# A change to a kernel

A Trainium2 kernel in raw Bass. Each change is traced through the code before it is run; then its result is given, and at the end why.

## The inputs

From the reference program:

~~~python
kernel_name = 'mk_decoder_postln_d1_seqx_r4_22a567'
~~~

The reference program's inputs, by name, type and shape:

~~~text
x: float32 [4, 512, 512]
itok_BxS_13_99985: int32 [4, 512]
ctx_2048: float32 [4, 512, 512]
L0_attn_w_attn: float32 [512, 1536]
L0_attn_b_attn: float32 [1536]
L0_attn_w_proj: float32 [512, 512]
L0_attn_b_proj: float32 [512]
L0_ffn_Wr: float32 [512, 8]
L0_ffn_Wg: float32 [8, 512, 352]
L0_ffn_Wu: float32 [8, 512, 352]
L0_ffn_Wd: float32 [8, 352, 512]
L0_ffn_Sg: float32 [512, 1408]
L0_ffn_Su: float32 [512, 1408]
L0_ffn_Sd: float32 [1408, 512]
L0_ffn_Wsg: float32 [512, 1]
~~~

## The kernel

This version passes the check below. Parts that the changes do not touch are left out, as marked.

~~~python
from contextlib import ExitStack
import numpy as np
import concourse.bass as bass
from concourse import mybir
F32 = mybir.dt.float32
F32R = mybir.dt.float32r
F16 = mybir.dt.float16
BF16 = mybir.dt.bfloat16
I32 = mybir.dt.int32
U32 = mybir.dt.uint32
ALU = mybir.AluOpType
ACT = mybir.ActivationFunctionType
# ... lines 13 to 15 left out
ONE = 1
BELOW_ALL = -1e30
def attention_steps(B, QT, NG):
    def product(kind, *at):
        return [(kind, *at, part) for part in range(3)]
# ... lines 21 to 28 left out
    steps = []
# ... lines 30 to 36 left out
    for s in range(NG):
        b, at = s // 4, s % 4
        fill = []
        if at == 0 and b:
            for i in range(QT):
                fill += product("V", b, i)
        if at == 1:
            turn = [("XT", b + 1, i) for i in range(QT)] if b + 1 < B else []
            out = [product("PR", b - 1, i) for i in range(QT)] if b else [[]] * QT
            fill += turn[:2] + out[0] + out[1] + out[2] + turn[2:] + out[3]
            if b:
                fill += [("LN1", b - 1, i) for i in range(QT)]
        if s == NG - 2:
            fill += [("CW", n) for n in range(5)]
        if s == NG - 1:
            fill += [("CW", n) for n in range(5, 9)]
# ... lines 53 to 62 stand in the diff
                steps += [("M", s)]
        if not head:
            steps += p1[:2] + [("M", s)]
            p1 = p1[2:]
        else:
            p1 = p1[4:]
        if s:
            for n, j in enumerate(order):
                steps += [("PV", s - 1, j)] + p1[n:n + 1] + p2[n:n + 1]
                if n == 1 and at == 3 and b:
                    steps += [("LZ", b)]
            p1, p2 = p1[4:], p2[4:]
        p2 = [x for pair in zip(p1, p2) for x in pair] + p2[len(p1):]
        keep = 0 if len(fill) > 4 or s == NG - 1 else 3
        left = p2[len(p2) - keep:]
        p2 = p2[:len(p2) - keep]
# ... lines 79 to 95 stand in the diff
    steps += [("PV", NG - 1, j) for j in order] + [("NH", 0), ("CW", 9), ("NH", 1)]
    steps += product("PR", b, 0) + product("PR", b, 1) + [("LN1", b, 0)]
    steps += product("PR", b, 2) + [("LN2", b, 0), ("LN1", b, 1), ("ST", b, 0)]
    steps += product("PR", b, 3) + [("LN1", b, 2), ("LN2", b, 1), ("LN1", b, 3), ("ST", b, 1)]
    for i in (2, 3):
        steps += [("LN2", b, i), ("ST", b, i)]
    steps += [("CW", n) for n in range(10, 16)]
    return steps
def attention_phase(nc, sems, acc, store, ident, powm, pos, table, x, w_attn, b_attn, w_proj, b_proj, tokens, ctx_w, sorted_x1, sorted_x2):
    B, T, C = x.shape
    H, D = 16, 32
    KC = C // P
    QT = T // P
    G = H // 4
    NG = B * G
# ... lines 111 to 115 left out
    NT = B * QT
    NS = table.shape[2]
    steps = attention_steps(B, QT, NG)
# ... lines 119 to 127 left out
    hi_order = {}
    for s in steps:
        if s[0] in ("XT", "CW") or (s[0] in ("Q", "K") and s[-1] == 2):
            hi_order[s[:-1] if s[0] in ("Q", "K") else s] = len(hi_order)
# ... lines 132 to 153 left out
    with ExitStack() as ctx:
        def sb(name, shape, dt):
            return ctx.enter_context(nc.sbuf_tensor(f"attn_{name}", shape, dt))
        def sem(name):
            return sems.enter_context(nc.semaphore(f"attn_{name}"))
# ... lines 159 to 220 left out
        w_in = [sem(f"w_in{n}") for n in range(4)]
        wp_in = sem("wp_in")
        z_rest_in = sem("z_rest_in")
        w_hi_done = sem("w_hi_done")
        w_lo_done = sem("w_lo_done")
        bqk_in = sem("bqk_in")
        bias_in = sem("bias_in")
        cw_in = [sem("cw_in2"), sem("cw_in3")]
        x_ready = [sem("x_ready0"), sem("x_ready1")]
        z_in = sem("z_in")
        x0_in = [x_ready[0], x_ready[1], z_rest_in, z_rest_in]
        zb_done = sem("zb_done")
        sh_full = [sem("sh_full0"), sem("sh_full1")]
        sh_free = [sem("sh_free0"), sem("sh_free1")]
        hi_done = sem("hi_done")
        stack_in = sem("stack_in")
        s_full = sem("s_full")
        max_done = sem("max_done")
        e_full = sem("e_full")
        exp_done = sem("exp_done")
        mask_done = sem("mask_done")
# ... lines 242 to 245 left out
        yl_done = sem("yl_done")
        zsum_done = sem("zsum_done")
        stats_done = sem("stats_done")
        mv_done = sem("mv_done")
        veps_done = sem("veps_done")
        rstd_done = sem("rstd_done")
        x1_done = sem("x1_done")
        x1_out = sem("x1_out")
        cw_rows = [x_in[:, 0, :], x_in[:, 1, :], zero[:], bv[:]]
        def cw_landed(n):
            return (x_ready[n % 4], 16 * (2 * (B - 1) + 2 + n // 4)) if n % 4 < 2 else (cw_in[n % 4 - 2], 16 * (n // 4 + 1))
        block = ctx.enter_context(nc.Block())
        @block.sync
        def _(sp):
            def load_x(b, i):
                if b > 1:
                    was = ("XT", b - 1, i + 2)
                    sp.wait_ge(sh_full[bank_of[was]], use_of[was] + 1)
                sp.dma_start(x_in[:, i % 2, :], x[b, i * P:(i + 1) * P, :]).then_inc(x_ready[i % 2], 16)
            for n in range(2):
                sp.dma_start(raw[0][:, 2 * n:2 * n + 2, :], w_attn[2 * n * P:(2 * n + 2) * P, 0:C].rearrange("(k p) n -> p k n", p=P)).then_inc(w_in[n], 16)
# ... lines 267 to 272 stand in the diff
            sp.dma_start(bp[:], b_proj.partition_broadcast(P)).then_inc(bias_in, 16)
            sp.wait_ge(w_lo_done, 2)
            sp.dma_start(p_f[:, 0:4, :], w_proj.rearrange("(k p) n -> p k n", p=P)).then_inc(wp_in, 16)
            pieces = [(rows, done, n, min(n + 3, rows.shape[0] // P))
                      for rows, done in ((sorted_x1, clear1_done), (sorted_x2, clear2_done))
                      for n in range(0, rows.shape[0] // P, 3)]
            n_clear1, n_clear2 = (sum(piece[1] is done for piece in pieces) for done in (clear1_done, clear2_done))
# ... lines 280 to 283 left out
            def load_cw(n):
# ... lines 285 to 287 left out
                elif n == 3:
                    was = ("V", B - 1, QT - 1)
                    sp.wait_ge(sh_free[bank_of[was]], use_of[was] + 1)
                else:
                    was = ("XT", B - 1, n + 2) if n < 2 else ("CW", n - 4)
# ... lines 293 to 295 left out
            for s in steps:
                if s[0] in ("Q", "K") and s[-1] == 2:
                    qk, g = "QK".index(s[0]), s[1]
                    sp.wait_ge(sh_free[bank_of[s[:2]]], use_of[s[:2]] + 1)
                    if g >= 3 and qk == 0:
                        sp.wait_ge(e_full, UNITS * (g - 2))
                    dst = (qS, kS)[qk][g % 3]
                    parts = (ch_hi, ch_hi, ch_lo) if qk == 0 else (ch_hi, ch_lo, ch_hi)
                    if qk == 1 and g < 2:
# ... lines 305 to 319 stand in the diff
                    load_cw(s[1] + 4)
            sp.wait_ge(x1_out, 16 * QT * B)
        @block.gpsimd
        def _(pool):
            pool.memset(ident[:], 0.0).then_inc(zero_ready, 1)
            pool.wait_ge(zero_ready, 1)
            pool.affine_select(out=ident[:], in_=ident[:], compare_op=ALU.not_equal, fill=1.0, base=0,
# ... lines 327 to 348 left out
            for n, part in enumerate(kS):
                if n:
                    pool.wait_ge(onehot_done, n)
                pool.tensor_copy(part[AUX:AUX + 4, :, :],
                                 onehot[AUX:AUX + 4, :].unsqueeze(2).broadcast_to([4, 4, T])).then_inc(onehot_done, 1)
            pool.wait_ge(onehot_done, 3)
            for s in steps:
                kind = s[0]
                if kind == "P2":
# ... lines 358 to 361 left out
                    at = blocks[:, 0:1, :] if u < 4 else blocks[:, 0:4:3, :] if u < 8 else blocks[:, 0:4:2, :]
                    pool.affine_select(out=at, in_=at, compare_op=ALU.is_ge, fill=drop, base=0,
                                       pattern=[[0, at.shape[1]], [1, P]], channel_multiplier=-1).then_inc(mask_done, 1)
                elif kind == "YH":
                    g = s[1]
                    pool.wait_ge(yh_done, g + 1)
                    pool.tensor_tensor(yT_lo[:, g % 4, :], y_f, yT_hi[:, g % 4, :].bitcast(F32), ALU.subtract).then_inc(yl_done, 1)
                elif kind == "ZB":
                    b = s[1]
                    if b == 0:
                        pool.wait_ge(bias_in, 32)
                        for i in range(QT):
                            pool.wait_ge(x0_in[i], 16)
# ... lines 375 to 384 left out
                elif kind == "ST":
# ... lines 386 to 391 left out
                    pool.indirect_dma_start(out=sorted_x1, out_offset=bass.IndirectOffsetOnAxis(ap=pos[:, t:t + 1], axis=0),
# ... lines 393 to 398 left out
        def _(pe):
# ... lines 400 to 413 left out
                a, c = ((0, 0), (1, 0), (0, 1))[s[-1]]
                for k in range(KC):
                    last = pe.matmul(out, lhs[a](k), rhs[c](k), start=(s[-1] == 0 and k == 0), stop=(s[-1] == 2 and k == KC - 1))
                give(s, last)
            for s in steps:
                kind = s[0]
                if kind == "XT":
                    b, i = s[1:]
                    out = take(s)
                    if b:
                        pe.wait_ge(x_ready[i % 2], 16 * (2 * (b - 1) + i // 2 + 2))
                    else:
                        pe.wait_ge(x0_in[i], 16)
                    rows = x_in[:, i % 2, :] if b else z[:, i, :]
                    for k in range(KC):
                        last = pe.transpose(out[:, k * P:(k + 1) * P], rows[:, k * P:(k + 1) * P], ident[:])
                    give(s, last)
                elif kind == "CW":
                    n = s[1]
                    out = take(s)
                    pe.wait_ge(*cw_landed(n))
# ... lines 435 to 460 left out
                elif kind == "PR":
                    b, i = s[1:3]
                    t0 = i * P
                    if (b, i, s[-1]) == (B - 1, QT // 2, 0):
                        pe.wait_ge(yl_done, 4 * B + 1)
# ... lines 466 to 523 left out
        def _(act):
# ... lines 525 to 527 left out
            for s in steps:
                kind = s[0]
                if s == ("XT", 0, 0):
                    for n in range(2):
                        act.wait_ge(w_in[n], 16)
                        act.copy(w_hi[:, 2 * n:2 * n + 2, 0:C], raw[0][:, 2 * n:2 * n + 2, :]).then_inc(w_hi_done, 1)
                if s == ("Q", 0, 0):
                    for n in (1, 2):
                        act.wait_ge(w_in[n + 1], 16)
                        act.copy(w_hi[:, :, n * C:(n + 1) * C], raw[n]).then_inc(w_hi_done, 1)
                    act.wait_ge(bqk_in, 16)
                if kind == "XT":
                    i = s[2]
                    act.wait_ge(sh_full[bank_of[s]], use_of[s] + 1)
                    act.copy(xT_hi[:, :, i * P:(i + 1) * P], psT[:, bank_of[s], :].rearrange("p (k t) -> p k t", k=KC)).then_inc(hi_done, 1)
                    if s[1] and i < 2:
                        act.dma_start(x_in[:, i, :], x[s[1], (i + 2) * P:(i + 3) * P, :]).then_inc(x_ready[i], 16)
                elif kind == "CW":
                    e, k = s[1] // KC, s[1] % KC
                    act.wait_ge(sh_full[bank_of[s]], use_of[s] + 1)
                    act.copy(cw_hi[:, e, :, k * P:(k + 1) * P],
                             psT[:, bank_of[s], :].rearrange("p (c n) -> p c n", c=KC)).then_inc(hi_done, 1)
                elif kind in ("Q", "K") and s[-1] == 2:
                    g = s[1]
                    qk = "QK".index(kind)
                    act.wait_ge(sh_full[bank_of[s[:2]]], use_of[s[:2]] + 1)
                    if qk == 0 and g:
# ... lines 555 to 563 stand in the diff
                        act.wait_ge(sh_free[bank_of[s[:2]]], use_of[s[:2]] + 1)
                        for i in range(4):
                            act.dma_start(kS[g % 3][D:2 * D, i, :].bitcast(F32),
                                          ch_lo[i * D:(i + 1) * D, 1, :].bitcast(F32)).then_inc(stack_in, 16)
                    if s == ("K", 0, 2):
                        act.wait_ge(wp_in, 16)
                        act.copy(wp_hi[:], p_f[:, 0:4, :]).then_inc(w_hi_done, 1)
# ... lines 571 to 583 left out
                elif kind == "YH":
# ... lines 585 to 589 left out
                    act.copy(yT_hi[:, g % 4, :], y_f).then_inc(yh_done, 1)
                elif kind == "NH":
                    g, at = NG - 1, slice(s[1] * T // 2, (s[1] + 1) * T // 2)
                    act.wait_ge(norm_done, g + s[1] + 1)
                    act.copy(yT_hi[:, g % 4, at], y_f[:, at]).then_inc(yh_done, 1)
        @block.vector
        def _(dve):
# ... lines 597 to 601 left out
            def full(ap, shape, at):
                return ap.unsqueeze(at).broadcast_to(shape)
            for s in steps:
                kind = s[0]
                if s == ("XT", 0, 0):
                    for n in range(2):
                        part = (slice(None), slice(2 * n, 2 * n + 2), slice(0, C))
                        dve.wait_ge(w_hi_done, n + 1)
                        dve.tensor_tensor(w_lo[part], raw[0][:, 2 * n:2 * n + 2, :], w_hi[part].bitcast(F32), ALU.subtract).then_inc(w_lo_done, 1)
                if s in (("Q", 0, 0), ("K", 0, 0)):
                    n = 1 + "QK".index(s[0])
                    part = (slice(None), slice(None), slice(n * C, (n + 1) * C))
                    dve.wait_ge(w_hi_done, n + 2)
                    dve.tensor_tensor(w_lo[part], raw[n], w_hi[part].bitcast(F32), ALU.subtract).then_inc(w_lo_done, 1)
                if s == ("Q", 0, 0):
                    dve.wait_ge(consts_ready, 4)
                if kind == "XT":
                    i = s[2]
                    dst = (slice(None), slice(None), slice(i * P, (i + 1) * P))
                    dve.wait_ge(hi_done, hi_order[s] + 1)
                    dve.tensor_tensor(xT_lo[dst], psT[:, bank_of[s], :].rearrange("p (k t) -> p k t", k=KC),
                                      xT_hi[dst].bitcast(F32), ALU.subtract).then_inc(sh_free[bank_of[s]], 1)
                elif kind == "CW":
                    e, k = s[1] // KC, s[1] % KC
                    dst = (slice(None), e, slice(None), slice(k * P, (k + 1) * P))
                    dve.wait_ge(hi_done, hi_order[s] + 1)
                    dve.tensor_tensor(cw_lo[dst], psT[:, bank_of[s], :].rearrange("p (c n) -> p c n", c=KC),
                                      cw_hi[dst].bitcast(F32), ALU.subtract).then_inc(sh_free[bank_of[s]], 1)
                elif kind == "RT1":
# ... lines 631 to 636 left out
                    then(dve.tensor_tensor(sel.rearrange("p t e -> p e t"), above[:, 0:E, :], above[:, 1:E + 1, :], ALU.subtract))
# ... lines 638 to 668 left out
                elif kind in ("Q", "K") and s[-1] == 2:
                    g = s[1]
                    qk = "QK".index(kind)
                    if s == ("Q", 0, 2):
                        dve.wait_ge(bqk_in, 16)
                    dve.wait_ge(hi_done, hi_order[s[:2]] + 1)
                    dve.scalar_tensor_tensor(ch_lo[:, qk, :], psT[:, bank_of[s[:2]], :], bqk[:, qk * G + g % 4:qk * G + g % 4 + 1],
                                             ch_hi[:, qk, :].bitcast(F32), ALU.add, ALU.subtract).then_inc(sh_free[bank_of[s[:2]]], 1)
                elif kind == "V" and s[-1] == 2:
# ... lines 678 to 681 left out
                    if s == ("V", 0, 2, 2):
                        dve.wait_ge(w_hi_done, 5)
                        dve.tensor_tensor(wp_lo[:], p_f[:, 0:4, :], wp_hi[:].bitcast(F32), ALU.subtract).then_inc(w_lo_done, 1)
# ... lines 685 to 693 left out
                elif kind == "NORM":
                    g, part = s[1:]
                    if part == 0:
                        dve.wait_ge(pv_done, QT * (g + 1))
                        dve.transpose(flip, psN[:]).then_inc(flip_done, 1)
                    elif part == 1:
# ... lines 700 to 708 left out
                elif kind == "NH":
                    g, half = NG - 1, s[1]
                    at, n = slice(half * T // 2, (half + 1) * T // 2), T // D // 2
                    blocks = flip[:, at].rearrange("p (a d) -> p a d", d=D)
# ... lines 713 to 716 left out
                    dve.transpose(flip[:, at], psN[:, at]).then_inc(flip_done, 1)
# ... lines 718 to 722 left out
                    dve.tensor_tensor(y_f[:, at], psO[:, at], flip[:, at], ALU.mult).then_inc(norm_done, 1)
                    dve.wait_ge(yh_done, g + half + 1)
                    dve.tensor_tensor(yT_lo[:, g % 4, at], y_f[:, at], yT_hi[:, g % 4, at].bitcast(F32), ALU.subtract).then_inc(yl_done, 1)
# ... lines 726 to 739 left out
                elif kind == "LN2":
                    b, i = s[1:]
                    dve.wait_ge(rstd_done, b * QT + i + 1)
                    dve.tensor_scalar(z[:, i, :], z[:, i, :], mv[:, i, 0:1], rstd[:, i:i + 1],
                                      ALU.subtract, ALU.mult).then_inc(x1_done, 1)
# ... lines 745 to 755 left out
def chosen_phase(nc, sems, store, ident, powm, table, C, sorted_x, sorted_y, E):
    KC = C // P
    NS = table.shape[2]
    with ExitStack() as ctx:
        def sb(name, shape, dt):
            return ctx.enter_context(nc.sbuf_tensor(f"chosen_{name}", shape, dt))
        def sem(name):
            return sems.enter_context(nc.semaphore(f"chosen_{name}"))
# ... lines 764 to 800 left out
        def _(sp):
            def load_x(s):
                sp.dma_start(xs[:, s % 4, :], sorted_x[s * P:(s + 1) * P, :]).then_inc(xs_in[s % 4], 16)
            for s in range(4):
                load_x(s)
            for s in range(NS):
                sp.wait_ge(x2_done, s + 1)
                sp.dma_start(sorted_y[s * P:(s + 1) * P, :], z[:, s % 4, :]).then_inc(stored[s % 4], 16)
                if s + 4 < NS:
                    sp.wait_ge(z_done, s + 1)
                    load_x(s + 4)
# ... lines 812 to 817 left out
        def _(pe):
# ... lines 819 to 825 left out
            def weights(s):
                e = pe.value_load(table[0:1, 0, s:s + 1], min_val=0, max_val=E - 1)
                return [lambda k, w=w: w[:, bass.ds(e, 1), k, :].rearrange("p a n -> p (a n)") for w in (w_hi, w_lo)]
# ... lines 829 to 861 left out
        def _(act):
            def high_x(s):
# ... lines 864 to 866 left out
                act.copy(xT_hi[s % 2][:], psX[:, s % 2, :].rearrange("p (k n) -> p k n", k=KC)).then_inc(x_high, 1)
            high_x(0)
            for s in range(NS):
# ... lines 870 to 878 left out
                act.copy(hT_hi[s % 2][:], psH[:, s % 2, :].rearrange("p (k n) -> p k n", k=KC)).then_inc(h_high, 1)
        @block.vector
        def _(dve):
            def low_x(s):
                dve.wait_ge(x_high, s + 1)
                dve.tensor_tensor(xT_lo[s % 2][:], psX[:, s % 2, :].rearrange("p (k n) -> p k n", k=KC),
                                  xT_hi[s % 2][:].bitcast(F32), ALU.subtract).then_inc(x_low, 1)
# ... lines 886 to 899 left out
            def normalise(s):
                dve.wait_ge(rstd_done, s + 1)
                dve.tensor_scalar(z[:, s % 4, :], z[:, s % 4, :], mv[:, s % 2, 0:1], rstd[:, s % 2:s % 2 + 1],
                                  ALU.subtract, ALU.mult).then_inc(x2_done, 1)
            low_x(0)
            for s in range(NS):
# ... lines 906 to 914 left out
                dve.tensor_tensor(hT_lo[s % 2][:], psH[:, s % 2, :].rearrange("p (k n) -> p k n", k=KC),
                                  hT_hi[s % 2][:].bitcast(F32), ALU.subtract).then_inc(h_low, 1)
# ... lines 917 to 921 left out
def routed_phase(nc, sems, ident, powm, acc, x2_in, chosen_pos, chosen_y, chosen_stored, out_dram, sorted_x, sorted_y, router, experts, shared):
    NT, C = acc.shape[1:]
    KC = C // P
    E, F, TOP = experts[0].shape[0], experts[0].shape[2], 2
    FC = -(-F // P)
    rows = [min(P, F - f * P) for f in range(FC)]
    full = F // P
    NS = TOP * NT + E - 1
    CH = shared[0].shape[1] // P
    RW = E + 1
    QN = 512
    NQ = NT * P // QN
    QT = QN // P
    HALF = NQ // 2
    steps = [(q, c) for q in range(NQ) for c in range(CH)]
    PART = HALF * CH
    WG, WD = KC * F, FC * C
    WU = 2 * KC * P
    with ExitStack() as ctx:
        def sb(name, shape, dt):
            return ctx.enter_context(nc.sbuf_tensor(f"routed_{name}", shape, dt))
        def sem(name):
            return sems.enter_context(nc.semaphore(f"routed_{name}"))
        first = sb("first", [P, 2 * KC * HALF * QN], F32R)
        later = sb("later", [P, 2 * KC * HALF * QN], F32R)
        SW, GW = 2 * (WU + C), 2 * WG
        AT = 2 * SW - 2 * GW
        sraw = sb("sraw", [P, 2, WU + C], F32)
        gu_raw = sb("gu_raw", [P, GW], F32)
        held = sb("held", [P, AT + 4 * GW], F32R)
        s_hi, s_lo = (held[:, n * SW:(n + 1) * SW].rearrange("p (b w) -> p b w", b=2) for n in range(2))
        gu_hi, gu_lo = (held[:, AT:].rearrange("p (b h w) -> p b h w", b=2, h=2)[:, :, n, :] for n in range(2))
# ... lines 954 to 958 left out
        x_hi, x_lo = (part[:].rearrange("p b (k n) -> p b k n", k=KC) for part in (h_hi, h_lo))
# ... lines 960 to 963 left out
        pos = [sb(f"pos{k}", [P, NT], U32) for k in range(TOP)]
        coef = [sb(f"coef{k}", [P, NT], F32) for k in range(TOP)]
        gate = sb("gate", [P, NT], F32)
        sel = [sb(f"sel{k}", [P, NT, E], F32) for k in range(TOP)]
# ... lines 968 to 985 left out
        lg = gu_raw[:, 0:NT * RW].rearrange("p (t e) -> p t e", t=NT)
        ex, pr, rank, picked, posf, within, total = (gu_raw[:, 256 + 128 * n:256 + 128 * (n + 1)].rearrange("p (t e) -> p t e", t=NT)
                                                     for n in range(7))
        counted = gu_raw[:, 256 + 128 * 5:256 + 128 * 7]
        pre = gu_raw[:, 1216:1216 + (NT + 1) * E].rearrange("p (t e) -> p t e", e=E)
        more = gu_raw[:, 1408:1408 + E * NT].rearrange("p (e t) -> p e t", e=E)
        before = gu_raw[:, 1536:1536 + E * E].rearrange("p (e f) -> p e f", e=E)
        row, picked1, ntile, ends, base = (gu_raw[:, 1600 + 16 * n:1600 + 16 * (n + 1)] for n in range(5))
        ntile, base, ends = ntile[:, 0:E], base[:, 0:E], ends[:, 0:E + 1]
        some = gu_raw[0:1, 1680:1680 + E]
        iota_s = gu_raw[0:1, 1700:1700 + NS]
        tabf = gu_raw[0:1, 1740:1740 + 3 * NS].rearrange("p (r s) -> p r s", r=3)
        past = gu_raw[0:1, 1860:1860 + NS * (E - 1)].rearrange("p (s e) -> p s e", e=E - 1)
        lgT = gu_raw[0:RW, 2140:2140 + QN]
# ... lines 1000 to 1036 left out
        s_h = sem("s_h")
# ... lines 1038 to 1042 left out
        gu_in = [sem("gate_in"), sem("up_in")]
        gu_high = sem("gu_high")
        gu_low = sem("gu_low")
# ... lines 1046 to 1060 left out
        got_in = [sem(f"got_in{r}") for r in range(4)]
        added = sem("added")
        stats_done = sem("stats_done")
        mv_done = sem("mv_done")
        veps_done = sem("veps_done")
        rstd_done = sem("rstd_done")
        out_done = sem("out_done")
        stored = sem("stored")
        block = ctx.enter_context(nc.Block())
# ... lines 1070 to 1075 stand in the diff
            return eng.value_load(kind[0:1, s:s + 1], min_val=0, max_val=high)
        @block.sync
        def _(sp):
            def load_shared(n):
                c, slot = steps[n][1], n % 2
                for m in range(2):
                    sp.dma_start(sraw[:, slot, m * KC * P:(m + 1) * KC * P].rearrange("p (k n) -> p k n", k=KC),
# ... lines 1083 to 1089 left out
            def load_x(s):
                sp.dma_start(xs[:, s % 3, :], sorted_x[s * P:(s + 1) * P, :]).then_inc(xs_in[s % 3], 16)
            def load_up(s):
                changed, version = entry(sp, t_changed, s, 1), entry(sp, t_version, s, E - 1)
                e = entry(sp, t_expert, s, E - 1)
                with sp.If(changed > 0):
                    sp.wait_ge(gu_low, ONE + version * 2)
                    for m in range(2):
                        sp.dma_start(gu_raw[:, m * WG:(m + 1) * WG].rearrange("p (k f) -> p k f", k=KC),
                                     experts[m][bass.ds(e, 1)].rearrange("a (k p) f -> p (a k) f", p=P)).then_inc(gu_in[m], 16)
            def load_down(s):
                changed, version = entry(sp, t_changed, s, 1), entry(sp, t_version, s, E - 1)
                e = entry(sp, t_expert, s, E - 1)
                with sp.If(changed > 0):
                    sp.wait_ge(wd_low, ONE + version)
                    parts = wdraw[:].rearrange("p (k c) -> p k c", k=FC)
                    sp.dma_start(parts[:, 0:full, :], experts[2][bass.ds(e, 1), 0:full * P, :]
                                 .rearrange("a (k p) c -> p (a k) c", p=P)).then_inc(wdraw_in, 16)
                    sp.dma_start(parts[0:rows[-1], full, :], experts[2][bass.ds(e, 1), full * P:F, :]
# ... lines 1109 to 1122 left out
            for n in range(PART):
                shared_step(n)
                if n == PART - 6:
# ... lines 1126 to 1129 left out
            for q in range(NQ):
                sp.wait_ge(scattered[q], 16 * QT * TOP)
            for s in range(3):
                load_x(s)
# ... lines 1134 to 1136 left out
            for s in range(NS):
                if s + 3 < NS:
                    sp.wait_ge(x_turned, s + 1)
                    load_x(s + 3)
# ... lines 1141 to 1147 left out
            for n in range(PART, len(steps)):
# ... lines 1149 to 1155 left out
        def _(pool):
            for s in (*gu_in, gu_low, wd_low, wdraw_in):
                pool.sem_inc(s, ONE)
            for done, count in chosen_stored:
                pool.wait_ge(done, count)
            for t in range(NT):
                pool.indirect_dma_start(out=acc[:, t, :], out_offset=None, in_=chosen_y,
                                        in_offset=bass.IndirectOffsetOnAxis(ap=chosen_pos[:, t:t + 1], axis=0)).then_inc(x2_in[t if t < QT else QT - 1 + t // QT], 16)
# ... lines 1164 to 1170 left out
            pool.wait_ge(filled, 2)
            pool.affine_select(out=below[:], in_=below[:], compare_op=ALU.is_gt, fill=0.0, base=0,
                               pattern=[[1, P]], channel_multiplier=-1).then_inc(consts, 1)
            pool.affine_select(out=before, in_=before, compare_op=ALU.is_gt, fill=0.0, base=0,
                               pattern=[[1, E], [-1, E]], channel_multiplier=0).then_inc(consts, 1)
            pool.wait_ge(pos_done, TOP)
            pool.memset(wdraw[rows[-1]:P, WD - C:WD], 0.0).then_inc(filled, 2)
# ... lines 1178 to 1183 stand in the diff
            def power(t, n):
                pool.wait_ge(veps_done, n + 1)
                pool.tensor_tensor(rstd[:, t:t + 1], veps[:, t:t + 1], powm[:, 0:1], ALU.pow).then_inc(rstd_done, 1)
            pool.wait_ge(y_stored[0], 16 * ((NS + 1) // 2))
            pool.wait_ge(y_stored[1], 16 * (NS // 2))
            pool.wait_ge(x_turned, NS)
            def gather(t):
                for k in range(TOP):
                    n = t * TOP + k
                    if n >= 4:
                        pool.wait_ge(added, n - 3)
                    pool.indirect_dma_start(out=got[:, n % 4, :], out_offset=None, in_=sorted_y,
                                            in_offset=bass.IndirectOffsetOnAxis(ap=pos[k][:, t:t + 1], axis=0)).then_inc(got_in[n % 4], 16)
# ... lines 1197 to 1202 stand in the diff
                    power(FINAL_AT[n], FINAL_AT[n])
            for t in LAST:
                power(t, t)
        @block.tensor
        def _(pe):
            def turn(t):
                if t < QT:
# ... lines 1210 to 1217 left out
            def moving(q):
                at = (q % HALF) * QN
                return [lambda k, x=x: x[q // HALF][:, k, at:at + QN] for x in (xT_hi, xT_lo)]
# ... lines 1221 to 1234 left out
            def shared_up(n, between=None):
                q, slot = steps[n][0], n % 2
                pe.wait_ge(su_low, n + 1)
                if n >= 2:
                    pe.wait_ge(s_h, n - 1)
                x = moving(q)
                for m, out in ((0, s_gate[slot]), (1, s_up[slot])):
                    if n == COUNT_AT and m == 1:
                        pe.wait_ge(count_read, 1)
                    at = m * KC * P
                    for g, (w, x_part) in enumerate(((s_hi, x[0]), (s_hi, x[1]), (s_lo, x[0]))):
                        for k in range(KC):
                            last = pe.matmul(out, w[:, slot, at + k * P:at + (k + 1) * P], x_part(k),
# ... lines 1248 to 1251 left out
            def shared_down(n, tiles=range(QT)):
# ... lines 1253 to 1256 left out
                for i in tiles:
                    if c == 0 and n >= CH:
                        pe.wait_ge(s_read, (n // CH - 1) * QT + i + 1)
                    if n == 0 and i == 2:
                        pe.wait_ge(logit_read, NQ)
                    if n == 0 and i == 3:
                        pe.wait_ge(lg_done, NQ)
                    h = [held[:, slot, i * P:(i + 1) * P] for held in (h_hi, h_lo)]
                    pe.matmul(s_y[i], h[0], w[0], start=(c == 0), stop=False)
                    pe.matmul(s_y[i], h[0], w[1], start=False, stop=False)
# ... lines 1267 to 1273 stand in the diff
                pe.wait_ge(s_h, COUNT_AT - 1)
                s = sel_b[:].rearrange("p t e -> p (t e)")
                out = s_up[COUNT_AT % 2]
                pe.matmul(out[:, 0:NT * E], below[:], s, start=True, stop=True)
                pe.matmul(out[:, NT * E:2 * NT * E], ones[:], s, start=True, stop=True).then_inc(count_full, 1)
            def turn_x(s):
                pe.wait_ge(xs_in[s % 3], 16 * (s // 3 + 1))
# ... lines 1281 to 1285 left out
            def up(s, b):
# ... lines 1287 to 1289 left out
                x = [lambda k, part=part: part[:, s % 2, k, :] for part in (x_hi, x_lo)]
                for m, out in ((0, t_gate[s % 2]), (1, t_up[s % 2])):
                    if s < 2 and m == 1:
                        pe.wait_ge(s_read, (HALF - 1) * QT + s + 1)
                    w = [lambda k, part=part: part[:, bass.ds(b, 1), m * WG + k * F:m * WG + (k + 1) * F].rearrange("p a n -> p (a n)")
                         for part in (gu_hi, gu_lo)]
# ... lines 1296 to 1306 left out
            def down(s, b):
# ... lines 1308 to 1311 left out
                w = [lambda k, x=x: x[0:rows[k], bass.ds(b, 1), k * C:(k + 1) * C].rearrange("p a n -> p (a n)") for x in (wd_hi, wd_lo)]
# ... lines 1313 to 1331 left out
            for n in range(2, PART):
                if n == COUNT_AT:
# ... lines 1334 to 1337 left out
            shared_down(PART - 1)
# ... lines 1339 to 1349 left out
            shared_up(PART)
            down(NS - 1, was)
            pe.wait_ge(y_copied, NS)
            for n in range(PART + 1, len(steps)):
# ... lines 1354 to 1357 left out
        def _(act):
            def split_up(n):
# ... lines 1360 to 1363 left out
                act.copy(s_hi[:, slot, 0:WU], sraw[:, slot, 0:WU]).then_inc(su_high, 1)
            def split_down(n):
# ... lines 1366 to 1368 left out
                act.copy(s_hi[:, slot, WU:WU + C], sraw[:, slot, WU:WU + C]).then_inc(sd_high, 1)
# ... lines 1370 to 1375 left out
            def high_h(n):
                slot = n % 2
                act.wait_ge(s_h, n + 1)
                if n >= 2:
                    act.wait_ge(s_down, n - 1)
                act.copy(h_hi[:, slot, :], h_f[:, slot, :]).then_inc(s_h_high, 1)
            def shared_step(n):
                if n + 1 < len(steps) and n != PART - 1:
                    split_up(n + 1)
                silu(n)
                high_h(n)
                if n + 1 < len(steps) and n != PART - 1:
                    split_down(n + 1)
            def turn_x(s):
                act.wait_ge(x_turned, s + 1)
# ... lines 1391 to 1402 stand in the diff
                    act.copy(wd_hi[:, bass.ds(b, 1), :].rearrange("p a n -> p (a n)"), wdraw[:]).then_inc(wd_high, 1)
            def split_first(part):
                if part < 2:
                    cols = slice(part * WG, (part + 1) * WG)
                    act.wait_ge(gu_in[part], ONE + 16)
                    act.copy(gu_hi[:, 1, cols], gu_raw[:, cols]).then_inc(gu_high, 1)
                else:
                    act.wait_ge(wdraw_in, ONE + 32)
                    act.copy(wd_hi[:, 1, :], wdraw[:]).then_inc(wd_high, 1)
            def copy_y(s):
# ... lines 1413 to 1415 left out
                act.copy(y_sb[:, s % 2, :], t_y).then_inc(y_copied, 1)
            def turn_hi(t):
                act.wait_ge(turn_full, t + 1)
                at = (t % (HALF * QT)) * P
                act.copy(xT_hi[t // (HALF * QT)][:, :, at:at + P], turned[t % 2].rearrange("p (k n) -> p k n", k=KC)).then_inc(turn_high, 1)
# ... lines 1421 to 1423 left out
            act.copy(wr_hi[:], wr_raw[:]).then_inc(wr_done, 1)
# ... lines 1425 to 1441 left out
            for n in range(2, PART):
                shared_step(n)
                if n == 2:
                    act.wait_ge(shifted, 1)
                    act.activation(ex, ex, ACT.Exp).then_inc(exp_done, 1)
                    act.activation(gate[:], lg[:, :, E], ACT.Exp, scale=-1.0).then_inc(exp_done, 1)
                if FIRST_AT <= n < FIRST_AT + 2:
                    split_first(n - FIRST_AT)
            turn_x(0)
# ... lines 1451 to 1457 stand in the diff
                    act.wait_ge(h_done, s)
                act.activation(t_silu[:], t_gate[s % 2], ACT.Silu).then_inc(silu_done, 1)
                if s + 1 < NS:
                    turn_x(s + 1)
                else:
# ... lines 1463 to 1473 stand in the diff
            copy_y(NS - 1)
            for n in range(PART, len(steps)):
                shared_step(n)
        @block.vector
        def _(dve):
            stage = [0]
            def then(ins):
# ... lines 1481 to 1483 left out
            def bcast(ap, shape, at):
                return ap.unsqueeze(at).broadcast_to(shape)
            def route_softmax():
                whole = [P, NT, E]
                then(dve.tensor_reduce(row, lg[:, :, 0:E], AX, ALU.max))
                dve.tensor_tensor(ex, lg[:, :, 0:E], bcast(row, whole, 2), ALU.subtract).then_inc(shifted, 1)
# ... lines 1490 to 1507 left out
            def route_select():
                dve.tensor_scalar(sel_b[:], rank, float(TOP), None, ALU.is_lt).then_inc(sel_done, 1)
                for k in range(TOP):
# ... lines 1511 to 1520 left out
            def route_places():
# ... lines 1522 to 1531 left out
                for k in range(TOP):
# ... lines 1533 to 1536 left out
            def route_tables():
# ... lines 1538 to 1545 left out
                then(dve.tensor_tensor(table[:, 2, 1:NS], tabf[:, 1, 1:NS], tabf[:, 1, 0:NS - 1], ALU.subtract))
# ... lines 1547 to 1551 left out
            def split_up(n):
                slot = n % 2
                dve.wait_ge(su_high, n + 1)
                dve.tensor_tensor(s_lo[:, slot, 0:WU], sraw[:, slot, 0:WU], s_hi[:, slot, 0:WU].bitcast(F32), ALU.subtract).then_inc(su_low, 1)
            def split_down(n):
                slot = n % 2
                dve.wait_ge(sd_high, n + 1)
                dve.tensor_tensor(s_lo[:, slot, WU:WU + C], sraw[:, slot, WU:WU + C], s_hi[:, slot, WU:WU + C].bitcast(F32),
                                  ALU.subtract).then_inc(sd_low, 1)
            def make_h(n):
                slot = n % 2
                dve.wait_ge(s_silu, n + 1)
                dve.tensor_tensor(h_f[:, slot, :], s_up[slot], h_f[:, slot, :], ALU.mult).then_inc(s_h, 1)
            def low_h(n):
                slot = n % 2
                dve.wait_ge(s_h_high, n + 1)
                dve.tensor_tensor(h_lo[:, slot, :], h_f[:, slot, :], h_hi[:, slot, :].bitcast(F32), ALU.subtract).then_inc(s_h_low, 1)
            def shared_step(n):
                if n + 1 < len(steps) and n != PART - 1:
# ... lines 1571 to 1573 left out
                if n + 1 < len(steps) and n != PART - 1:
                    split_down(n + 1)
            def shared_out(q):
                dve.wait_ge(s_down, (q + 1) * CH)
                for i in range(QT):
                    t = q * QT + i
                    if q < HALF:
                        dve.wait_ge(scattered[q], 16 * QT * TOP)
                    elif (t, q) != (HALF * QT + QT - 1, HALF):
                        dve.wait_ge(added, (t + 1) * TOP)
                    dve.scalar_tensor_tensor(acc[:, t, :], s_y[i], gate[:, t:t + 1], acc[:, t, :], ALU.mult, ALU.add).then_inc(s_read, 1)
            def turn_x(s):
                dve.wait_ge(x_high, s + 1)
                dve.tensor_tensor(x_lo[:, s % 2], t_x[s % 2].rearrange("p (k n) -> p k n", k=KC), x_hi[:, s % 2].bitcast(F32),
                                  ALU.subtract).then_inc(x_low, 1)
            def plan(s):
                return entry(dve, t_changed, s, 1), entry(dve, t_version, s, E - 1), entry(dve, t_slot, s, 1)
            def split_first(part):
                if part < 2:
                    cols = slice(part * WG, (part + 1) * WG)
                    dve.wait_ge(gu_high, part + 1)
                    dve.tensor_tensor(gu_lo[:, 1, cols], gu_raw[:, cols], gu_hi[:, 1, cols].bitcast(F32), ALU.subtract).then_inc(gu_low, 1)
# ... lines 1596 to 1608 stand in the diff
                    dve.tensor_tensor(wd_lo[:, bass.ds(b, 1), :].rearrange("p a n -> p (a n)"), wdraw[:],
                                      wd_hi[:, bass.ds(b, 1), :].rearrange("p a n -> p (a n)").bitcast(F32), ALU.subtract).then_inc(wd_low, 1)
            def routed_add(t):
                for k in range(TOP):
                    n = t * TOP + k
                    dve.wait_ge(got_in[n % 4], 16 * (n // 4 + 1))
                    if k:
# ... lines 1616 to 1626 left out
            def normalise(t):
                dve.wait_ge(rstd_done, t + 1)
                dve.tensor_scalar(acc[:, t, :], acc[:, t, :], mv[:, t, 0:1], rstd[:, t:t + 1], ALU.subtract, ALU.mult).then_inc(out_done, 1)
            def turn_lo(t):
                dve.wait_ge(turn_high, t + 1)
                at = (t % (HALF * QT)) * P
                dst = (slice(None), slice(None), slice(at, at + P))
                half = t // (HALF * QT)
                dve.tensor_tensor(xT_lo[half][dst], turned[t % 2].rearrange("p (k n) -> p k n", k=KC), xT_hi[half][dst].bitcast(F32),
                                  ALU.subtract).then_inc(turn_low, 1)
# ... lines 1637 to 1647 left out
            dve.tensor_tensor(wr_lo[:], wr_raw[:], wr_hi[:].bitcast(F32), ALU.subtract).then_inc(wr_done, 1)
# ... lines 1649 to 1674 left out
            for n in range(2, PART):
# ... lines 1676 to 1690 left out
                elif n == 9:
                    route_tables()
                elif FIRST_AT <= n < FIRST_AT + 2:
                    split_first(n - FIRST_AT)
                if n % CH == 0 and n:
                    shared_out(n // CH - 1)
            turn_x(0)
# ... lines 1698 to 1704 stand in the diff
                    dve.wait_ge(h_turned, s - 1)
                dve.tensor_tensor(t_h[:, s % 2, :], t_up[s % 2], t_silu[:], ALU.mult).then_inc(h_done, 1)
                if s + 1 < NS:
                    turn_x(s + 1)
                else:
# ... lines 1710 to 1719 stand in the diff
            for n in range(PART, len(steps)):
                shared_step(n)
                if n == PART + CH:
                    shared_out(HALF)
                if n in ADD_AT:
                    routed_add(ADD_AT[n])
                if n in FINAL_AT:
                    t = FINAL_AT[n]
                    if t < HALF * QT:
                        dve.wait_ge(added, (t + 1) * TOP)
# ... lines 1730 to 1739 left out
def decoder_kernel(nc, x, itok, ctx_w, w_attn, b_attn, w_proj, b_proj, wr, wg, wu, wd, sg, su, sd, wsg, out):
    B, T, C = x.shape
    NT, E, KC = B * T // P, ctx_w.shape[0], C // P
# ... lines 1743 to 1747 left out
    with ExitStack() as keep, ExitStack() as sems:
# ... lines 1749 to 1752 left out
        x2_in = [sems.enter_context(nc.semaphore(f"x2_in{n}")) for n in range(T // P + B - 1)]
# ... lines 1754 to 1780 left out
~~~

## The check

Each version is built for the chip and then run in the instruction-level simulator with its race detector on. The run must end, and the outputs must be finite and agree with the reference within bounds. A version can fail by a data race, a semaphore race, a deadlock, NaN or inf, wrong values, a read of memory that it has not written, or a refusal by the build. The simulator fills memory that was never written with NaN and refuses most reads of bytes that still belong to an earlier tile.

## Change 1, to the kernel above

~~~diff
--- before.py
+++ after.py
@@ -53,10 +53,7 @@
         head = product("Q", s + 2) + product("K", s + 2) if s + 2 < NG else []
         p1 = [("P1", s + 1, u) for u in range(10)] if s + 1 < NG else []
         p2 = [("P2", s, u) for u in range(10)]
-        late = at == 1 and b > 0
         norm = [("NORM", s - 1, n) for n in range(3)] if s else []
-        if norm and not late:
-            norm += [("YH", s - 1)]
         for n, one in enumerate(head):
             steps += [one] + left[n:n + 1] + (p1[n - 2:n - 1] if n >= 2 else [])
             if n == 3:
@@ -79,17 +76,16 @@
         slots = []
         for m, one in enumerate(p2):
             one = [one] + norm[m:m + 1]
-            if m == 1 and at == 2 and b:
-                one += [("LN2", b - 1, i) for i in range(QT)]
-            if m == 2 and at == 2 and b:
-                one += [("ST", b - 1, i) for i in range(QT)]
             if m in (6, 9) and s == 0:
                 one += [("RT2", 1 + m // 9)]
             slots += [one]
         slots[-1] += norm[len(p2):]
         steps += spread(slots, fill)
-        if late:
+        if s:
             steps += [("YH", s - 1)]
+        if at == 2 and b:
+            for i in range(QT):
+                steps += [("LN2", b - 1, i), ("ST", b - 1, i)]
         if at == 3:
             steps += [("ZB", b)]
     b = B - 1
@@ -267,6 +263,8 @@
             for i in range(2):
                 sp.dma_start(z[:, i, :], x[0, i * P:(i + 1) * P, :]).then_inc(x0_in[i], 16)
             sp.dma_start(z[:, 2:4, :], x[0, 2 * P:4 * P, :].rearrange("(t p) c -> p t c", p=P)).then_inc(x0_in[2], 16)
+            for i in range(2):
+                load_x(1, i)
             for n in (1, 2):
                 sp.dma_start(raw[n], w_attn[:, n * C:(n + 1) * C].rearrange("(k p) n -> p k n", p=P)).then_inc(w_in[n + 1], 16)
             sp.dma_start(bv[:], b_attn[2 * C:3 * C].partition_broadcast(P)).then_inc(bias_in, 16)
@@ -305,15 +303,17 @@
                         continue
                     for r, part in enumerate(parts):
                         for i in range(4):
+                            if (qk, g, r) == (1, 2, 1):
+                                continue
                             sp.dma_start(dst[r * D:(r + 1) * D, i, :].bitcast(F32),
                                          part[i * D:(i + 1) * D, qk, :].bitcast(F32)).then_inc(stack_in, 16)
-                    if qk == 1 and g % 4 == 2 and g // 4 + 1 < B:
+                    if qk == 1 and g % 4 == 2 and 1 < g // 4 + 1 < B:
                         load_x(g // 4 + 1, 0)
                         load_x(g // 4 + 1, 1)
                     if (qk, g) == (1, NG - 1):
                         for n in range(4):
                             load_cw(n)
-                    if g >= 2:
+                    if g >= 3:
                         for _ in range(min(2, len(pieces))):
                             clear()
                 if s[0] == "CW" and s[1] + 4 < E * KC:
@@ -555,9 +555,10 @@
                         act.wait_ge(stack_in, STACK * g)
                     act.activation(ch_hi[:, qk, :], psT[:, bank_of[s[:2]], :], ACT.Identity,
                                    bias=bqk[:, qk * G + g % 4:qk * G + g % 4 + 1]).then_inc(hi_done, 1)
-                    if qk == 1 and g < 2:
-                        act.wait_ge(hi_done, hi_order[s[:2]] + 1)
-                        for r in (0, 2):
+                    if qk == 1 and g < 3:
+                        if g < 2:
+                            act.wait_ge(hi_done, hi_order[s[:2]] + 1)
+                        for r in (0, 2) if g < 2 else ():
                             for i in range(4):
                                 act.dma_start(kS[g % 3][r * D:(r + 1) * D, i, :].bitcast(F32),
                                               ch_hi[i * D:(i + 1) * D, 1, :].bitcast(F32)).then_inc(stack_in, 16)
@@ -1070,6 +1071,7 @@
         FINAL_AT = {PART + t: t for t in range(HALF * QT)}
         FINAL_AT.update({PART + CH + 1 + i: HALF * QT + i for i in range(QT)})
         FIRST_AT = PART - 4
+        COUNT_AT = 8
         ADD_AT = {PART + t: t for t in range(NT)}
         LAST = [(NQ - 1) * QT + i for i in range(QT)]
         def entry(eng, kind, s, high):
@@ -1178,6 +1180,7 @@
             for n, landed in enumerate(x2_in):
                 pool.wait_ge(landed, 16 if n < QT else 16 * QT)
             for t in range(NT):
+                pool.wait_ge(s_h, COUNT_AT + 2 + t // 2)
                 for k in range(TOP):
                     pool.indirect_dma_start(out=sorted_x, out_offset=bass.IndirectOffsetOnAxis(ap=pos[k][:, t:t + 1], axis=0),
                                             in_=acc[:, t, :], in_offset=None).then_inc(scattered[t // QT], 16)
@@ -1197,6 +1200,10 @@
             gather(0)
             gather(1)
             for n in range(PART, len(steps)):
+                if n == PART + NT:
+                    for r in range(4):
+                        pool.wait_ge(got_in[r], 16 * (TOP * NT // 4))
+                    pool.drain()
                 if n in ADD_AT and ADD_AT[n] + 2 < NT:
                     gather(ADD_AT[n] + 2)
                 if n in FINAL_AT:
@@ -1267,7 +1274,6 @@
                     last = pe.matmul(s_y[i], h[1], w[0], start=False, stop=(c == CH - 1))
                 if QT - 1 in tiles:
                     last.then_inc(s_down, 1)
-            COUNT_AT = 8
             def counts():
                 pe.wait_ge(consts, 5)
                 pe.wait_ge(sel_done, 1)
@@ -1391,12 +1397,11 @@
                 act.copy(x_hi[:, s % 2], t_x[s % 2].rearrange("p (k n) -> p k n", k=KC)).then_inc(x_high, 1)
             def plan(s):
                 return entry(act, t_changed, s, 1), entry(act, t_version, s, E - 1), entry(act, t_slot, s, 1)
-            def split_gu(changed, version, b):
+            def split_gu(m, changed, version, b):
                 with act.If(changed > 0):
-                    for m in range(2):
-                        part = slice(m * WG, (m + 1) * WG)
-                        act.wait_ge(gu_in[m], ONE + version * 16 + 16)
-                        act.copy(gu_hi[:, bass.ds(b, 1), part].rearrange("p a n -> p (a n)"), gu_raw[:, part]).then_inc(gu_high, 1)
+                    part = slice(m * WG, (m + 1) * WG)
+                    act.wait_ge(gu_in[m], ONE + version * 16 + 16)
+                    act.copy(gu_hi[:, bass.ds(b, 1), part].rearrange("p a n -> p (a n)"), gu_raw[:, part]).then_inc(gu_high, 1)
             def split_w(changed, version, b):
                 with act.If(changed > 0):
                     act.wait_ge(wdraw_in, ONE + version * 32 + 32)
@@ -1451,7 +1456,8 @@
             split_first(2)
             plans = [plan(1)]
             act.wait_ge(s_down, PART)
-            split_gu(*plans[0])
+            for m in range(2):
+                split_gu(m, *plans[0])
             for s in range(NS):
                 act.wait_ge(up_full, s + 1)
                 if s:
@@ -1463,11 +1469,13 @@
                     split_up(PART)
                 if s + 2 < NS:
                     plans.append(plan(s + 2))
-                    split_gu(*plans[1])
+                    split_gu(0, *plans[1])
                 if s:
                     copy_y(s - 1)
                 act.wait_ge(h_turned, s + 1)
                 act.copy(hT_hi[:, s % 2], t_hT[:, 0:FC * P].rearrange("p (k n) -> p k n", k=FC)).then_inc(h_high, 1)
+                if s + 2 < NS:
+                    split_gu(1, *plans[1])
                 if s + 1 < NS:
                     split_w(*plans.pop(0))
             split_down(PART)
@@ -1596,13 +1604,12 @@
                 else:
                     dve.wait_ge(wd_high, 1)
                     dve.tensor_tensor(wd_lo[:, 1, :], wdraw[:], wd_hi[:, 1, :].bitcast(F32), ALU.subtract).then_inc(wd_low, 1)
-            def split_gu(changed, version, b):
+            def split_gu(m, changed, version, b):
                 with dve.If(changed > 0):
-                    for m in range(2):
-                        part = slice(m * WG, (m + 1) * WG)
-                        dve.wait_ge(gu_high, version * 2 + m + 1)
-                        dve.tensor_tensor(gu_lo[:, bass.ds(b, 1), part].rearrange("p a n -> p (a n)"), gu_raw[:, part],
-                                          gu_hi[:, bass.ds(b, 1), part].rearrange("p a n -> p (a n)").bitcast(F32), ALU.subtract).then_inc(gu_low, 1)
+                    part = slice(m * WG, (m + 1) * WG)
+                    dve.wait_ge(gu_high, version * 2 + m + 1)
+                    dve.tensor_tensor(gu_lo[:, bass.ds(b, 1), part].rearrange("p a n -> p (a n)"), gu_raw[:, part],
+                                      gu_hi[:, bass.ds(b, 1), part].rearrange("p a n -> p (a n)").bitcast(F32), ALU.subtract).then_inc(gu_low, 1)
             def split_w(changed, version, b):
                 with dve.If(changed > 0):
                     dve.wait_ge(wd_high, version + 1)
@@ -1698,7 +1705,8 @@
             shared_out(HALF - 1)
             split_first(2)
             plans = [plan(1)]
-            split_gu(*plans[0])
+            for m in range(2):
+                split_gu(m, *plans[0])
             for s in range(NS):
                 dve.wait_ge(silu_done, s + 1)
                 if s >= 2:
@@ -1710,10 +1718,12 @@
                     split_up(PART)
                 if s + 2 < NS:
                     plans.append(plan(s + 2))
-                    split_gu(*plans[1])
+                    split_gu(0, *plans[1])
                 dve.wait_ge(h_high, s + 1)
                 dve.tensor_tensor(hT_lo[:, s % 2], t_hT[:, 0:FC * P].rearrange("p (k n) -> p k n", k=FC),
                                   hT_hi[:, s % 2].bitcast(F32), ALU.subtract).then_inc(h_low, 1)
+                if s + 2 < NS:
+                    split_gu(1, *plans[1])
                 if s + 1 < NS:
                     split_w(*plans.pop(0))
             split_down(PART)
~~~

### Trace

1. Hunks in order.
   - Step builder: `YH` moves from the `norm` list to after `spread(slots, fill)` for every s > 0. `LN2` and `ST` of batch b-1 become pairs after it.
   - sp start: `load_x(1, i)` for i = 0, 1 is issued right behind the `z` loads. It touches `x_in[:, i, :]` and `x_ready[i]`.
   - sp stacking: the (K, 2, r=1) copies are skipped, the load guard becomes `1 < g // 4 + 1 < B`, and clears start at g >= 3.
   - act stacking: it now covers g < 3, with only the `ch_lo` part for g = 2.
   - Routed phase: `COUNT_AT` moves up. The scatters gain `wait_ge(s_h, COUNT_AT + 2 + t // 2)`. Pool gains waits on `got_in` and a `drain`. `split_gu` takes m and is issued in two places on act and dve.

2. Sizes. 128-column routing pieces viewed as (t e), together with `E * E` filling 1536 to 1600, give E = 8 and NT = 16. `out[3]` with `[[]] * QT` and the slots give QT = 4, so B = 4 and NG = 16.

3. Does the later `YH` break the yT or y_f reuse? `YH(s-1)` follows all `NORM(s-1)` parts and precedes iteration s+1, where `NORM(s)` rewrites `y_f`. At at == 1, `YH(4b)` writes slot 0 after `PR(b-1)` in `fill`, as `late` arranged before. At s = 4b, `YH(4b-1)` comes before those `PR` steps. act, pool and dve all walk the one list, so none waits on a step placed behind it there.

4. `LN2`/`ST` at at == 2: the `LN1` steps of b-1 lie in the fill of at == 1. `ZB(b)` and `LZ(b)` come at at == 3, later than these. Each `ST(b-1, i)` follows its own `LN2(b-1, i)`. The bodies of `ST` and `LN1` are left out, but the order of producers before consumers is kept.

5. The (K, 2) stacking. sp skips r = 1, which is 4 copies. act issues `kS[2][D:2 * D, i, :]` from `ch_lo`, also 4 copies, after `act.wait_ge(sh_free[bank_of[s[:2]]], use_of[s[:2]] + 1)`, so dve has written `ch_lo`. The total on `stack_in` per g is unchanged, so `act.wait_ge(stack_in, STACK * g)` at Q of g = 3 still counts both queues. The r = 0 and r = 2 copies remain on sp for g = 2, so no row is lost.

6. Clears from g >= 3. `sorted_x1` has 19 tiles, giving 7 pieces, and `sorted_x2` has 39, giving 13: 20 in all. Two per Q and K for g = 3 to 15 allow 52, so every piece is still issued.

7. The early `load_x(1, i)`. Memory first: `b > 1` is false, so no wait precedes it, and the printed lines show no earlier use of `x_in`. The next load into the slot is act's, after `sh_full` of `XT(1, i)`. The guard on the later site stops a second load of batch 1. Total counts agree: `z` gives 16, `x[1]` gives 32, act's reload gives 48. PE's formula `16 * (2 * (b - 1) + i // 2 + 2)` yields 32 for (1, 0) and 48 for (1, 2).

8. Now the semaphore itself. `x0_in = [x_ready[0], x_ready[1], z_rest_in, z_rest_in]`, so `sp.dma_start(z[:, 0, :], ...).then_inc(x0_in[0], 16)` increments `x_ready[0]`, and so does `load_x(1, 0)` three DMAs later. Between them sp executes no wait: only the `z[:, 1]` and `z[:, 2:4]` issues. Both are in flight together.
   - For XT(0, 0), PE does `pe.wait_ge(x0_in[0], 16)` and then transposes `z[:, 0, :]`.
   - With z at 10 engine increments and x[1] at 6, the value is 16 and the wait passes while rows of `z` are missing.
   - The same holds for i = 1 on `x_ready[1]`.

9. Does one issuing queue give an order that rescues this? The Trainium skill's DMA page says completion is not FIFO per issuing engine, and that two DMAs in flight sharing one semaphore let a wait pass before the first has fully landed, since the engines finish independently. Nothing in the code orders the second DMA behind PE's wait.

10. How did the old order avoid it? There `load_x(1, 0)` followed `sp.wait_ge(sh_free[...])` for K of g = 2. PE had by then done XT(0, 0), so the first 16 had landed in full. The `w_in[n]` semaphores, one per DMA, keep the same discipline. Waits for a shared total, such as `wait_ge(bias_in, 32)`, are sound; a wait for 16 of a possible 32 in flight is not. `pool.wait_ge(x0_in[i], 16)` in `ZB` at b = 0 is a second waiter at that value, less exposed since it comes later.

11. Scatter pacing. The largest wait is 8 + 2 + 7 = 17 for t = 15. dve's `shared_out(0)` at n = CH needs `scattered[0]`, hence t = 3 and s_h >= 11, while `make_h(CH)` has by then given CH + 1. That is safe for CH >= 10 and stuck for CH = 8. `ADD_AT` needs 2·CH >= 16. The added `n == PART + NT` branch would run only for CH > 8, which points to a larger CH, but the value is not printed. Any such hang would come in the last phase, after step 8.

12. Pool's new block: by n = PART + 13 all 32 gathers are issued, 8 on each `got_in[r]`, so 128 is reached. Each gather waits only on `added` from earlier adds. No cycle appears.

13. `split_gu` by halves. `gu_high` values remain version·2 + m + 1, act and dve run m = 0, hT, m = 1 in the same order, and both `plans[1]` uses precede `plans.pop(0)`. PE's transposes of h for tile s need no weights of s + 2. The slot overwritten belongs to up(s), closed by `act.wait_ge(up_full, s + 1)`.

14. Weighing. Step 8 is met at the very start, on every build, and rests on printed lines: two unordered DMAs on `x_ready[0]` and a wait at 16. A pass would need the detector to treat DMAs of one queue as completing in order. The hang of step 11 depends on an unprinted CH and would come later. The forecast is a semaphore race at PE's wait for `x0_in[0]`.

Verdict before the run: it fails with a semaphore race (chance of passing: 22 in 100).

### Result

The version failed with a semaphore race.

~~~text
SemaphoreRace: PE (I-1060) waits for semaphore $129 attn_x_ready0 >= 16, which can be met by SP (I-54) (incremented it to 16) and also by SP (I-57) (incremented it to 32): on hardware the wait may pass after either.
~~~

## Trying a fix

Step 8 found this fault. PE (I-1060) is XT(0, 0) waiting for `attn_x_ready0` >= 16, SP (I-54) the `z[:, 0, :]` load and SP (I-57) `load_x(1, 0)`; `x_ready[1]` has the same slip. Each second load needs an SP wait for the first 16.

~~~diff
--- before.py
+++ after.py
@@ -264,10 +264,11 @@
                 sp.dma_start(z[:, i, :], x[0, i * P:(i + 1) * P, :]).then_inc(x0_in[i], 16)
             sp.dma_start(z[:, 2:4, :], x[0, 2 * P:4 * P, :].rearrange("(t p) c -> p t c", p=P)).then_inc(x0_in[2], 16)
-            for i in range(2):
-                load_x(1, i)
             for n in (1, 2):
                 sp.dma_start(raw[n], w_attn[:, n * C:(n + 1) * C].rearrange("(k p) n -> p k n", p=P)).then_inc(w_in[n + 1], 16)
             sp.dma_start(bv[:], b_attn[2 * C:3 * C].partition_broadcast(P)).then_inc(bias_in, 16)
             sp.dma_start(bp[:], b_proj.partition_broadcast(P)).then_inc(bias_in, 16)
+            for i in range(2):
+                sp.wait_ge(x0_in[i], 16)
+                load_x(1, i)
             sp.wait_ge(w_lo_done, 2)
             sp.dma_start(p_f[:, 0:4, :], w_proj.rearrange("(k p) n -> p k n", p=P)).then_inc(wp_in, 16)
~~~

SP now issues each batch 1 load only after the 16 of its `z` load, so those increments are ordered after the ones that PE and pool count. The totals 16, 32 and 48 stay, and no new semaphore is needed. SP waits only for its own earlier loads, so no cycle arises. The start-up loads of weights and biases still go first. The remaining risk is a fault hidden so far, above all the `s_h` pacing of step 11, since `CH` is not printed. Chance of passing: 73 in 100.

The patched version passed the check.

The run confirms the cure: for i = 0 and 1, the load of `z[:, i, :]` lands before `load_x(1, i)` starts. No chip run was made. The patch gives up the overlap of those two loads. "Each second load needs an SP wait" is too strict: separate semaphores for the `z` loads would also do, with the later counts on `x_ready` lowered by 16. "The start-up loads of weights and biases still go first" is false for `w_proj`, issued behind the new waits. The move behind the weight and bias loads and the added waits were tested only together.

## Why change 1 failed

The rule that decides is about a wait for at least a count: an increment it does not count is safe when ordered after the wait, or after the increments that it counted; it races only when it is ordered after neither, as `load_x(1, i)` was here. The Trainium skill's DMA page gives the reason, since two DMAs in flight can fill one count together. Before the change, the `sh_free` wait for K of g = 2 gave that order. A chip could transpose rows of `z` that have not arrived (not run).

The trace in hindsight. The forecast was right. Step 8 decided it, with step 9 closing the escape through queue order and step 10 showing the order that the change removed. The numbers recount: 16, 32 and 48 on `x_ready[0]`, 20 clear pieces against 52, 17 as the largest pacing wait, 128 on each `got_in[r]`. Step 11 left a hang open for CH = 8; the repair does not touch those lines and the patched version passed, so the doubt is settled for the simulator. Steps 4, 6 (the tile counts of the sorted buffers), 11 and 13 rested partly on left-out lines. Step 14's remark on what a pass would need was a guess about the detector.

To carry over. When a DMA is moved earlier, list every other DMA on its semaphore, aliases in lists included, and check for each partial count that the later DMA is ordered after the wait itself or after the landing of the increments which it counts. Otherwise order it so, or give it a semaphore of its own.
